# A change to a kernel

A Trainium2 kernel in raw Bass. Each change is traced through the code before it is run; then its result is given, and at the end why.

## The inputs

The reference program's inputs, by name, type and shape:

~~~text
x: float32 [8, 128, 128]
ctx_768: float32 [8, 128, 96]
mask_BxS_bf1: bool [8, 128]
mask_BxS2_bf1: bool [8, 128]
mask_BxS2_bk0: bool [8, 128]
L0_attn_Wq: float32 [128, 1024]
L0_attn_Wk: float32 [128, 1024]
L0_attn_Wv: float32 [128, 1024]
L0_attn_Wo: float32 [1024, 128]
L0_xattn_Wq: float32 [128, 512]
L0_xattn_Wk: float32 [96, 512]
L0_xattn_Wv: float32 [96, 512]
L0_xattn_Wout: float32 [512, 128]
L0_xattn_bout: float32 [128]
L0_ffn_router_w: float32 [8, 128]
L0_ffn_w1: float32 [8, 128, 512]
L0_ffn_b1: float32 [8, 512]
L0_ffn_w2: float32 [8, 512, 128]
L0_ffn_b2: float32 [8, 128]
L1_attn_Wq: float32 [16, 128, 64]
L1_attn_Wk: float32 [16, 128, 64]
L1_attn_Wv: float32 [16, 128, 64]
L1_attn_proj_w: float32 [128, 1024]
L1_attn_proj_b: float32 [128]
L1_xattn_Wq: float32 [128, 128]
L1_xattn_Wk: float32 [96, 128]
L1_xattn_Wv: float32 [96, 128]
L1_xattn_W_film_in: float32 [128, 256]
L1_xattn_b_film_in: float32 [256]
L1_xattn_W_film_out: float32 [128, 256]
L1_xattn_b_film_out: float32 [256]
L1_xattn_g_norm_in: float32 [128]
L1_xattn_b_norm_in: float32 [128]
L1_xattn_g_norm_out: float32 [128]
L1_xattn_b_norm_out: float32 [128]
L1_xattn_g_ffn: float32 [128]
L1_xattn_b_ffn: float32 [128]
L1_xattn_W1: float32 [128, 512]
L1_xattn_b1: float32 [512]
L1_xattn_W2: float32 [512, 128]
L1_xattn_b2: float32 [128]
L1_xattn_log_dt: float32 [128]
L1_xattn_A_re: float32 [128, 64]
L1_xattn_A_im: float32 [128, 64]
L1_xattn_C_re: float32 [128, 64]
L1_xattn_C_im: float32 [128, 64]
L1_xattn_D_skip: float32 [128]
L1_xattn_mod_gate: float32 []
L1_ffn_wqkv: float32 [2, 128, 1536]
L1_ffn_q_scale: float32 [2, 64]
L1_ffn_k_scale: float32 [2, 64]
L1_ffn_wo: float32 [2, 512, 128]
L1_ffn_ln_g: float32 [2, 128]
L1_ffn_ln_b: float32 [2, 128]
L1_ffn_w1: float32 [2, 128, 682]
L1_ffn_b1: float32 [2, 682]
L1_ffn_w2: float32 [2, 341, 128]
L1_ffn_b2: float32 [2, 128]
L2_attn_Wq: float32 [128, 128]
L2_attn_bq: float32 [128]
L2_attn_Wk: float32 [128, 128]
L2_attn_bk: float32 [128]
L2_attn_Wv: float32 [128, 128]
L2_attn_bv: float32 [128]
L2_attn_Wo: float32 [128, 128]
L2_attn_bo: float32 [128]
L2_attn_rel_k_emb: float32 [257, 8]
L2_attn_rel_v_emb: float32 [257, 8]
L2_xattn_Wq: float32 [128, 128]
L2_xattn_Wk: float32 [96, 128]
L2_xattn_Wv: float32 [96, 128]
L2_xattn_Wo: float32 [128, 128]
L2_ffn_gate_w: float32 [128, 8]
L2_ffn_w1: float32 [8, 128, 512]
L2_ffn_w2: float32 [8, 512, 128]
L3_attn_Wq_down: float32 [128, 1024]
L3_attn_Wk_down: float32 [128, 1024]
L3_attn_Wv_down: float32 [128, 1024]
L3_attn_Wq_up_c: float32 [64, 4]
L3_attn_Wq_up_e: float32 [64, 4]
L3_attn_Wk_up_c: float32 [64, 4]
L3_attn_Wk_up_e: float32 [64, 4]
L3_attn_Wv_up: float32 [64, 8]
L3_attn_Wc: float32 [128, 128]
L3_xattn_ln_x_g: float32 [96]
L3_xattn_ln_x_b: float32 [96]
L3_xattn_ln_l_g: float32 [128]
L3_xattn_ln_l_b: float32 [128]
L3_xattn_qn_g: float32 [64]
L3_xattn_kn_g: float32 [64]
L3_xattn_Wq: float32 [128, 128]
L3_xattn_Wkv: float32 [256, 96]
L3_xattn_Wlkv: float32 [256, 128]
L3_xattn_Wo: float32 [128, 128]
L3_xattn_bo: float32 [128]
L3_ffn_w_g: float32 [128, 8]
L3_ffn_c_fc: float32 [8, 128, 512]
L3_ffn_c_proj: float32 [8, 512, 128]
~~~

## The kernel

This version passes the check below. Parts that the changes do not touch are left out, as marked.

~~~python
import itertools
from contextlib import ExitStack
import numpy as np
import concourse.bass as bass
from concourse import mybir
LAYERS = (0, 1, 2, 3, 4, 5, 6, 7, 8, 9, 10, 11)
ALU = mybir.AluOpType
ACT = mybir.ActivationFunctionType
F32 = mybir.dt.float32
BF16 = mybir.dt.bfloat16
AX_X = mybir.AxisListType.X
ds = bass.ds
P = 128
B = 8
# ... lines 15 to 17 left out
BANK = 512
# ... lines 19 to 21 left out
    def __init__(self, sem, names, base=0):
        self.sem, self.names, self.now, self.base = sem, list(names), 0, base
# ... lines 24 to 42 left out
    def at(self, name, it=0):
        place = self.names.index(name)
        if isinstance(it, int) and it == self.last_turn:
            place -= sum(n in self.left_out for n in self.names[:place])
        return (it + 1) * len(self.names) + (self.base + place + 1)
# ... lines 48 to 59 left out
    def count(self, name):
        if name not in self.counts:
            self.counts[name] = Count(self.sem(name))
        self.counts[name].base = self.counts[name].raised
        return self.counts[name]
    def loop_marks(self, name, names, loops):
        count = self.count(name)
# ... lines 67 to 77 left out
        for _ in range(n):
# ... lines 79 to 81 left out
        for _ in range(n):
# ... lines 83 to 93 left out
        self.tensor, self.at = tensor, 0
# ... lines 95 to 106 left out
def layer_l0_xattn(core, tag, w):
    nc, ps, norm = core.nc, core.ps, NormInBlock(core, ready=2)
    next_norm = NormInBlock(core, earlier=norm)
    H, K = 8, 64
    CH = H * K // P
# ... lines 112 to 123 left out
    (ones_set, x_out, biased, filled, emptied, scores, tops, shifted, turned, exped, valued, inverse, normed, added) = (
        core.count(n) for n in (
            "ones_set", "x_out", "x_biased", "bank_filled", "bank_emptied", "attn_scores", "attn_tops", "attn_shifted",
            "attn_turned", "attn_exped", "attn_valued", "attn_inverse", "attn_normed", "attn_added"))
    TURNS = range(-1, B + 2)
    first = [("k", 0, 0), ("q", 0, 0), ("q", 0, 1)] + [("k", 0, i) for i in range(1, CH)]
# ... lines 130 to 306 left out
        self.sem, self.raised, self.base = sem, 0, 0
    def up(self, by=1):
        self.raised += by
        return by
    def at(self, n, by=1):
        return self.base + (n + 1) * by
class NormInBlock:
    EVENTS = ("stats", "aggr", "eps", "rstd", "xn", "turned")
    def __init__(self, core, src=None, out=None, earlier=None, ready=0):
        self.core, self.nc, self.ready = core, core.nc, ready
# ... lines 317 to 331 left out
        nc, core, half = self.nc, self.core, B // 2
# ... lines 333 to 342 left out
        core, half = self.core, B // 2
# ... lines 344 to 356 left out
        core, half = self.core, B // 2
# ... lines 358 to 369 left out
class SmallHeads:
# ... lines 371 to 373 left out
    def __init__(self, core, c, wo, more=None, o=None):
        self.core, self.nc, self.wo = core, core.nc, wo
# ... lines 376 to 436 left out
    def pe_back(self, pe, b, bank):
# ... lines 438 to 440 left out
        t.then_inc(self.back.sem, self.back.up())
# ... lines 442 to 482 left out
    def dve_norm(self, dve, b, bank):
        dve.wait_ge(self.back.sem, self.back.at(b))
# ... lines 485 to 530 left out
def layer_l2_xattn(core, tag, w):
    nc, ps, norm = core.nc, core.ps, NormInBlock(core, ready=1)
# ... lines 533 to 538 left out
        core.count(n) for n in ("ones_set", "keys_made", "values_made", "keys_out", "keys_read",
                                                "keys_out1", "values_out", "x_out", "queries_made", "queries_out"))
    keys_dve = core.count("moved")
    half = lambda h: slice(h * BANK, h * BANK + BANK)
    made = lambda bank: ps[bank][:, :].rearrange("p (b h d) -> p b h d", b=4, h=16)
    with nc.Block(tag, no_gpsimd_drain=True) as block:
# ... lines 545 to 594 left out
        def _(act):
# ... lines 596 to 607 left out
            for h in range(2):
                act.wait_ge(values_made.sem, values_made.at(h))
                nc.scalar.copy(sm.values_in(h), made(2 + h)).then_inc(values_out.sem, values_out.up())
# ... lines 611 to 632 left out
def layer_l3_attn(core, tag, w):
    nc, ps, norm = core.nc, core.ps, NormInBlock(core, ready=1)
    ahead = NormTwice(core, core.xn, earlier=norm)
    c = Carve(core.scratch)
    down = [w.take(8, P) for _ in range(3)]
# ... lines 638 to 643 left out
    (ones_set, eff_made, eff_out, x_out, made, rotated, k_summed, q_summed, keys_out, values_made, values_out) = (
        core.count(n) for n in ("ones_set", "eff_made", "eff_out", "x_out", "made", "rotated",
                                                "k_summed", "q_summed", "keys_out", "values_made", "values_out"))
# ... lines 647 to 651 left out
    with nc.Block(tag, no_gpsimd_drain=True) as block:
# ... lines 653 to 671 left out
        def _(pe):
            def effective(n):
                width = (32, 32, 16)[n]
# ... lines 675 to 678 left out
            def project(h, n):
                nc.tensor.matmul(ps[MADE_BANKS[h][n]][:, :], ORDER[n], core.xnT[:, half(h)], start=True, stop=True) \
                    .then_inc(made.sem, made.up())
# ... lines 682 to 761 left out
        def _(dve):
            norm.dve(dve)
            def rotate(h, n):
                name, table = (("k", cos), ("ks", sin), ("q", cos), ("qs", sin))[n]
                dve.wait_ge(made.sem, made.at(4 * h + n))
# ... lines 767 to 792 left out
class Route:
    BANK_OF_SCORES = 7
    def __init__(self, core, tag, c, w):
        self.core, self.nc, self.tag = core, core.nc, tag
# ... lines 797 to 799 left out
        self.picks, self.before = [c.take(B, 8) for _ in range(2)], [c.take(B, 8) for _ in range(2)]
# ... lines 801 to 803 left out
        at = 64 * n
# ... lines 805 to 807 left out
    def pe(self, pe):
        for b in range(B):
            mm = self.nc.tensor.matmul(self.scores()[:, b * 8:(b + 1) * 8], self.core.xnT[:, b * P:(b + 1) * P], self.wr,
                                       start=True, stop=True)
        mm.then_inc(self.scored.sem, self.scored.up())
# ... lines 813 to 837 left out
class RouteToPlaces(Route):
    CAP = int(2 * 1.25 * B * P // 8)
    CAP += CAP % 2
    FIRST, LAST = 2, 7
    TILES = -(-(LAST - FIRST) * CAP // P)
# ... lines 843 to 857 left out
        self.spots, self.row, self.given = c.take(2 * B, n), c.take(2 * B), c.take(2 * B)
        self.cleared, self.placed, self.sourced = (core.count(f"route_{n}") for n in ("cleared", "chosen", "gates"))
# ... lines 860 to 864 left out
    def pe_counts(self, pe, k):
# ... lines 866 to 868 left out
        mm = nc.tensor.matmul(counts, ones, self.before[k].rearrange("p b e -> p (b e)"), start=False, stop=(k == 0))
        if k == 1:
            mm = nc.tensor.matmul(self.by_batch(counts), ones, self.before[0][:, B - 1:B, :].broadcast_to([P, B, 8]),
                                  start=False, stop=True)
        mm.then_inc(self.counted.sem, self.counted.up())
# ... lines 874 to 919 left out
    def dve_given(self, dve):
# ... lines 921 to 924 left out
        nc.vector.tensor_reduce(self.given, self.spots, AX_X, ALU.add).then_inc(self.sourced.sem, self.sourced.up())
def expert_beside(buffer, width, e):
    at = width + 2 * BANK * e
    return buffer[:, at:at + BANK], buffer[:, at + BANK:at + 2 * BANK]
def mixture(core, tag, c, buffer, w1, w2, act_func, route, aside=None):
    nc, ps, x, norm = core.nc, core.ps, core.x, NormInBlock(core, ready=2)
    other = None if aside is None else NormInBlock(core, aside, aside, earlier=norm)
    ahead = NormInBlock(core, earlier=norm if other is None else other)
    E, HC = 8, 4
    UNITS, COUNTS_AT, ASIDE_AT = 2 * E, 2, 4
    UP_BANKS, Y_BANKS = (0, 1, 2, 3), (4, 5, 6)
    beside = [expert_beside(buffer, core.width[tag], e) for e in range(2)]
    wa, wb = [a for a, _ in beside], [b.rearrange("p (c d) -> p c d", c=HC) for _, b in beside]
    hT = [c.take(HC, BANK) for _ in range(2)]
    half = lambda h: slice(h * BANK, h * BANK + BANK)
    x_out, up_made, up_out, down_made, added = (core.count(n) for n in (
        "x_out", "expert_up", "expert_act", "expert_down", "expert_added"))
    loads = [core.count(f"expert_weights{s}") for s in range(2)]
    with nc.Block(tag, no_gpsimd_drain=True) as block:
        @block.sync
        def _(sp):
            for e in range(2, E):
                sp.wait_ge(down_made.sem, down_made.at(2 * (e - 2) + 1))
                load = loads[e % 2]
                sp.dma_start(wa[e % 2], w1[e]).then_inc(load.sem, load.up(16))
                sp.dma_start(wb[e % 2].rearrange("p c d -> p (c d)"), w2[e]).then_inc(load.sem, load.up(16))
# ... lines 951 to 960 left out
        def _(pe):
            def up(u):
                e, h = u // 2, u % 2
                if h == 0 and e < 2:
                    pe.wait_ge(core.expert_ahead[e], 32 * (EXPERTS_AHEAD.index(tag) + 1))
                elif h == 0:
                    pe.wait_ge(loads[e % 2].sem, loads[e % 2].at(e // 2 - 1, 32))
                for i in range(HC):
                    if u > 0:
                        pe.wait_ge(up_out.sem, up_out.at((u - 1) * HC + i))
                    nc.tensor.matmul(ps[UP_BANKS[i]][:, :], wa[e % 2][:, i * P:(i + 1) * P], core.xnT[:, half(h)],
                                     start=True, stop=True).then_inc(up_made.sem, up_made.up())
            def down(u):
                e, h = u // 2, u % 2
                pe.wait_ge(up_out.sem, up_out.at(u * HC + HC - 1))
                if u >= 3:
                    pe.wait_ge(added.sem, added.at(u - 3))
                for t in range(4):
                    for i in range(HC):
                        mm = nc.tensor.matmul(ps[Y_BANKS[u % 3]][:, t * P:(t + 1) * P], hT[h][:, i, t * P:(t + 1) * P],
                                              wb[e % 2][:, i, :], start=(i == 0), stop=(i == HC - 1))
                mm.then_inc(down_made.sem, down_made.up())
# ... lines 983 to 989 left out
            for u in range(1, UNITS + 1):
                if u < UNITS:
                    up(u)
                if u == COUNTS_AT:
                    route.pe_counts(pe)
                if u > 0:
                    down(u - 1)
            core.keep_clock(UP_BANKS[0], 1)
        @block.scalar
        def _(act):
            act.wait_ge(norm.turned.sem, norm.half(norm.turned, 0))
            nc.scalar.copy(core.xnT[:, half(0)], ps[Y_BANKS[0]][:, :]).then_inc(x_out.sem, x_out.up())
            core.load_table(act_func)
            for u in range(UNITS):
                if u == 1:
                    core.load_table(ACT.Exp)
                    route.act(act)
                    core.load_table(act_func)
                if u >= 2:
                    act.wait_ge(down_made.sem, down_made.at(u - 2))
                for i in range(HC):
                    act.wait_ge(up_made.sem, up_made.at(u * HC + i))
                    nc.scalar.activation(hT[u % 2][:, i, :], ps[UP_BANKS[i]][:, :], act_func) \
                        .then_inc(up_out.sem, up_out.up())
        @block.vector
        def _(dve):
# ... lines 1016 to 1018 left out
            nc.vector.tensor_copy(core.xnT[:, half(1)], ps[Y_BANKS[1]][:, :]).then_inc(x_out.sem, x_out.up())
            route.dve(dve)
            dve.wait_ge(route.done.sem, route.done.at(0))
            for u in range(UNITS):
                if u == ASIDE_AT and other is not None:
                    other.dve(dve)
                dve.wait_ge(down_made.sem, down_made.at(u))
                if u >= 2:
                    dve.wait_ge(added.sem, added.at(u - 2))
                for t in range(4):
                    b = u % 2 * 4 + t
                    v = nc.vector.scalar_tensor_tensor(
                        out=x[:, b, :], in0=ps[Y_BANKS[u % 3]][:, t * P:(t + 1) * P],
                        scalar=route.gates[:, u // 2, b:b + 1], in1=x[:, b, :], op0=ALU.mult, op1=ALU.add)
# ... lines 1033 to 1036 left out
def pe_logits(core, pe, tag, wr, done):
    pe.wait_ge(*core.w_loaded[tag])
    for b in range(B):
        mm = core.nc.tensor.matmul(core.ps[0][:, b * 8:(b + 1) * 8], core.xnT[:, b * P:(b + 1) * P], wr,
                                   start=True, stop=True)
    mm.then_inc(done.sem, done.up())
# ... lines 1043 to 1070 left out
def layer_l3_ffn(core, tag, w, w1, w2):
    nc, ps, x, norm = core.nc, core.ps, core.x, NormInBlock(core, out=core.rows[:, :, 0:D], ready=2)
    E, HC = 8, 4
    c = Carve(core.scratch)
    route = RouteToPlaces(core, tag, c, w)
    CAP, FIRST, LAST, TILES = route.CAP, route.FIRST, route.LAST, route.TILES
    dense = lambda experts: [(e, h) for e in experts for h in range(2)]
    jobs = dense(range(FIRST)) + [(LAST, 0)] + [(e, None) for e in range(FIRST, LAST)] + [(LAST, 1)]
# ... lines 1079 to 1084 stand in the diff
    wa = [a for a, _ in beside] + [wa_rest[:, e, :] for e in range(E - 2)]
    wb = [b.rearrange("p (c d) -> p c d", c=HC) for _, b in beside] + [wb_rest[:, e] for e in range(E - 2)]
    hT = [c.take(HC, BANK) for _ in range(2)]
    taken, takenT = c.take(TILES, D + 1), c.take(TILES * P)
    made, back, sent = c.take(TILES, D), c.take(2 * B, D), c.take(TILES)
    assert c.at <= SCRATCH - B * (D + 1)
    half = lambda h: slice(h * BANK, h * BANK + BANK)
    flat = lambda ap: ap.rearrange("p a b -> p (a b)")
    groups = [slice(g, min(g + 4, TILES)) for g in range(0, TILES, 4)]
    x_out, up_made, up_out, down_made, added, filled, emptied = (core.count(n) for n in (
        "x_out", "expert_up", "expert_act", "expert_down", "expert_added", "bank_filled", "bank_emptied"))
    load, summed = core.count("experts_loaded"), core.count("rows_summed")
# ... lines 1097 to 1103 stand in the diff
        t = s * CAP // P
        if s % 2:
            return [(0, HALF, t, HALF), (HALF, P, t + 1, 0), (HALF + P, P, t + 2, 0)]
        return [(0, P, t, 0), (P, P, t + 1, 0), (2 * P, HALF, t + 2, 0)]
    with nc.Block(tag, no_gpsimd_drain=True) as block:
        @block.sync
        def _(sp):
            for first, last in ((2, 5), (5, 8)):
                to, rest = slice(first - 2, last - 2), slice(first, last)
# ... lines 1113 to 1115 left out
            for n, count in enumerate((4, 4, 8)):
                sp.wait_ge(put[n].sem, put[n].at(0, 16 * count))
            for g, tiles in enumerate(groups):
                sp.dma_start(taken[:, tiles, :], core.taken_dram[tiles.start * P:tiles.stop * P, :]
                             .rearrange("(t p) d -> p t d", p=P)).then_inc(fetched[g].sem, fetched[g].up(16))
            sp.wait_ge(stored.sem, stored.at(0, 16 * TILES))
            for h in range(2):
                for k in range(2):
                    first = 1 + (B * k + 4 * h) * P
                    sp.dma_start(back[:, B * k + 4 * h:B * k + 4 * h + 4, :],
                                 core.made_dram[first:first + 4 * P, :].rearrange("(t p) d -> p t d", p=P)) \
                        .then_inc(returned[2 * h + k].sem, returned[2 * h + k].up(16))
            for h in range(2):
                four = slice(4 * h, 4 * h + 4)
                sp.wait_ge(summed.sem, summed.at(2 * h + 1))
                sp.dma_start(core.out[:, four, :], x[:, four, :]).then_inc(core.stored, 16)
        @block.gpsimd
        def _(pool):
            route.pool(pool)
# ... lines 1135 to 1137 left out
            nc.gpsimd.tensor_scalar(core.rows[:, :, D], route.tokens, 1.0, None, ALU.mult).then_inc(named.sem, named.up())
# ... lines 1139 to 1142 left out
            for k in range(2):
                pool.wait_ge(route.placed.sem, route.placed.at(k))
# ... lines 1145 to 1147 left out
                        pool.wait_ge(named_again.sem, named_again.at(b // 4))
                    to = put[2 if k else b // 4]
                    nc.gpsimd.indirect_dma_start(core.taken_dram, bass.IndirectOffsetOnAxis(core.places[:, n:n + 1], 0),
                                                 core.rows[:, b, :], None).then_inc(to.sem, to.up(16))
            pool.wait_ge(to_send.sem, to_send.at(0))
# ... lines 1153 to 1159 stand in the diff
        def _(pe):
            def up(j, chunks=range(HC)):
                e, h = jobs[j]
                if e < 2:
                    pe.wait_ge(core.expert_ahead[e], 32 * (EXPERTS_AHEAD.index(tag) + 1))
                else:
                    pe.wait_ge(load.sem, load.at(0, 64))
                tokens = takenT[:, (e - FIRST) * CAP:(e - FIRST) * CAP + CAP] if h is None else core.xnT[:, half(h)]
                for i in chunks:
                    if j > 0:
                        pe.wait_ge(up_out.sem, up_out.at((j - 1) * HC + i))
                    nc.tensor.matmul(ps[UP_BANKS[i]][:, 0:N(j)], wa[e][:, i * P:(i + 1) * P], tokens,
                                     start=True, stop=True).then_inc(up_made.sem, up_made.up())
            def down(j):
                e, h = jobs[j]
                pe.wait_ge(up_out.sem, up_out.at(j * HC + HC - 1))
# ... lines 1176 to 1185 stand in the diff
                if g == 0:
                    pe.wait_ge(route.done.sem, route.done.at(0))
                elif g == 1:
                    pe.wait_ge(added.sem, added.at(A - 3))
                else:
# ... lines 1191 to 1194 left out
            norm.pe(pe, 0, Y_BANKS[0])
            pe.wait_ge(x_out.sem, x_out.at(0))
            up(0, range(2))
            norm.pe(pe, 1, Y_BANKS[1])
# ... lines 1199 to 1201 left out
            route.pe(pe)
            for j in range(1, A):
                up(j)
                if j < 3:
                    route.pe_counts(pe, j - 1)
                down(j - 1)
            down(A - 1)
            turn(0)
            turn(1)
# ... lines 1211 to 1221 stand in the diff
            act.wait_ge(norm.turned.sem, norm.half(norm.turned, 0))
            nc.scalar.copy(core.xnT[:, half(0)], ps[Y_BANKS[0]][:, :]).then_inc(x_out.sem, x_out.up())
            core.load_table(ACT.Gelu)
            def empty(g):
                act.wait_ge(filled.sem, filled.at(g))
# ... lines 1227 to 1229 left out
            for j in range(len(jobs)):
                if j == 1:
                    core.load_table(ACT.Exp)
                    route.act(act)
                    core.load_table(ACT.Gelu)
                if j == A:
                    empty(0)
                    empty(1)
                if j in (A + 1, A + 2):
                    empty(1 + j - A)
                if j >= 2:
                    act.wait_ge(down_made.sem, down_made.at(j - 2))
                for i in range(HC):
# ... lines 1243 to 1254 stand in the diff
                    half_at, full_at = (0, P) if (j - A) % 2 else (2 * P, 0)
                    nc.vector.tensor_copy(flat(made[:, full_tile:full_tile + 2, :]), bank[:, full_at:full_at + 2 * P])
                    v = nc.vector.tensor_copy(made[part:part + HALF, half_tile, :],
                                              bank[part:part + HALF, half_at:half_at + P])
                else:
                    if j >= 2:
                        dve.wait_ge(added.sem, added.at(j - 2 if j < A else 3))
                    for t in range(4):
                        b = 4 * h + t
                        v = nc.vector.scalar_tensor_tensor(
# ... lines 1265 to 1279 stand in the diff
                nc.vector.tensor_scalar(column, column, float(B * P), None, ALU.add) \
                    .then_inc(named_again.sem, named_again.up())
            norm.dve(dve)
            dve.wait_ge(norm.turned.sem, norm.half(norm.turned, 1))
            dve.wait_ge(x_out.sem, x_out.at(0))
            nc.vector.tensor_copy(core.xnT[:, half(1)], ps[Y_BANKS[1]][:, :]).then_inc(x_out.sem, x_out.up())
            route.dve(dve)
            dve.wait_ge(route.done.sem, route.done.at(0))
# ... lines 1288 to 1290 left out
            for j in range(1, A):
                add(j)
            route.dve_given(dve)
            for g in range(4):
                dve.wait_ge(fetched[g].sem, fetched[g].at(0, 16))
            route.link(nc.vector.scalar_tensor_tensor(out=sent, in0=taken[:, :, D], scalar=0.5, in1=route.idle,
                                                      op0=ALU.is_lt, op1=ALU.mult))
            route.link(nc.vector.tensor_tensor(sent, sent, taken[:, :, D], ALU.add))
            nc.vector.tensor_copy(core.sources[:, :], sent).then_inc(to_send.sem, to_send.up())
            for j in range(A, len(jobs)):
                add(j)
# ... lines 1302 to 1309 stand in the diff
    CAP = int(P * 2.0 / E) + 1
    N = B * CAP
    PARTS = ((0, 3), (3, 6), (6, 8))
    c = Carve(core.scratch)
    wr, b1, b2, tri, order = w.take(E), w.take(E, HC), w.take(E), w.take(P), w.take(CAP)
    placed, scored = w.take(B, E, CAP), w.take(B, E, CAP)
    given = [w.take(B, P)[0:CAP * (last - first)] for first, last in PARTS]
    wa, wb = c.take(E, HC * P), c.take(E, HC, D)
    taken, yT = c.take(E, B, CAP), c.take(B, E, CAP)
    hT = [c.take(HC, N) for _ in range(2)]
# ... lines 1320 to 1322 left out
    UP_BANKS, DOWN_BANKS, TURN_BANK, OUT_BANKS = (0, 1, 2), (3, 4), 5, (6, 7)
    half = lambda h: slice(h * BANK, h * BANK + BANK)
    flat = lambda ap: ap.rearrange("p a b -> p (a b)")
    (chain, logits_done, shifted, exp_done, ready, turned, chosen, back, masked, counted, x_out, found,
     weighed, gathered, copied, up, gelu, down, down_out, filled, emptied, spread, added) = (
        core.count(n) for n in (
            "route_chain", "route_logits", "route_shifted", "route_exp", "route_by_token", "route_by_expert",
            "route_chosen", "route_gates", "route_picks", "route_counts", "x_out", "attn_tops",
            "attn_shifted", "attn_scores", "qk_out", "attn_projected", "attn_exped", "attn_valued", "attn_outs",
            "bank_filled", "bank_emptied", "attn_turned", "attn_added"))
    weights_loaded = [core.count(f"expert_weights{n}") for n in range(2)]
    turns = [("given", k, h) for k in range(3) for h in range(2)] + [("out", k, h) for k in range(3) for h in range(2)]
    at = {1: {0: turns[0], 1: turns[1]}, 2: {0: turns[2], 1: turns[3]}, 3: {0: turns[4], 1: turns[5]},
          5: {0: turns[6], 1: turns[7]}, 7: {0: turns[8], 1: turns[9]}, 9: {0: turns[10], 1: turns[11]}}
    spread_at = {6: 0, 8: 1, 10: 2}
    with nc.Block(tag, no_gpsimd_drain=True) as block:
        @block.sync
        def _(sp):
            for n in range(2):
                four, load = slice(4 * n, 4 * n + 4), weights_loaded[n]
                sp.dma_start(wa[:, four, :], w1[four].rearrange("e p f -> p e f")).then_inc(load.sem, load.up(16))
                sp.dma_start(wb[:, four].rearrange("p e c d -> p e (c d)"), w2[four].rearrange("e p f -> p e f")) \
                    .then_inc(load.sem, load.up(16))
        @block.gpsimd
        def _(pool):
            for h in range(2):
                norm.pool(pool, h)
            pool.wait_ge(weighed.sem, weighed.at(3))
            conv_kernels(core, pool, 2)
        @block.tensor
        def _(pe):
# ... lines 1354 to 1367 left out
            nc.tensor.transpose(ps[1][0:64, 0:P], flat(prob), core.ident[:, :]).then_inc(turned.sem, turned.up())
            core.keep_clock(2, 2)
            pe.wait_ge(chosen.sem, chosen.at(0))
            nc.tensor.transpose(ps[2][:, 0:64], left, core.ident[0:64, 0:64]).then_inc(back.sem, back.up())
            pe.wait_ge(masked.sem, masked.at(0))
            nc.tensor.matmul(ps[3][:, 0:64], tri, flat(mask), start=True, stop=True).then_inc(counted.sem, counted.up())
# ... lines 1374 to 1383 left out
            def turn(task):
# ... lines 1385 to 1388 left out
                first, last = PARTS[k]
                if kind == "given":
                    pe.wait_ge(weighed.sem, weighed.at(2 * h + 1))
                else:
                    pe.wait_ge(down_out.sem, down_out.at(last - 1))
                for i in range(4):
                    src = (scored if kind == "given" else yT)[:, 4 * h + i, first:last, :].rearrange("p e c -> p (e c)")
# ... lines 1396 to 1398 left out
            for e in range(E + 3):
# ... lines 1400 to 1420 left out
                if 1 <= e <= E:
# ... lines 1422 to 1427 left out
                    m.then_inc(down.sem, down.up())
# ... lines 1429 to 1431 left out
        def _(act):
# ... lines 1433 to 1442 left out
            for e in range(E):
                if e >= 2:
                    act.wait_ge(down.sem, down.at(e - 2))
# ... lines 1446 to 1451 left out
        def _(dve):
# ... lines 1453 to 1467 left out
            dve.wait_ge(back.sem, back.at(0))
            nc.vector.tensor_copy(flat(mask), ps[2][:, 0:64]).then_inc(masked.sem, masked.up())
# ... lines 1470 to 1477 left out
            for n in range(B // 2):
                dve.wait_ge(found.sem, found.at(n))
                nc.vector.tensor_tensor(spots[1][:, by_two(n), :], spots[0][:, by_two(n), :], spread_out(prob, n),
                                        ALU.mult).then_inc(weighed.sem, weighed.up())
# ... lines 1482 to 1492 left out
            for e in range(E + 2):
                if e in at:
                    empty(at[e][0])
                if 1 <= e <= E:
                    dve.wait_ge(down.sem, down.at(e - 1))
# ... lines 1498 to 1506 left out
def layer_l0_attn(core, tag, w):
    nc, ps, norm = core.nc, core.ps, NormInBlock(core)
    ahead = NormInBlock(core, earlier=norm)
    CH, K = 8, 64
# ... lines 1511 to 1513 left out
    ek, ekT, us, gg, mm = c.take(CH, P), c.take(CH * P), c.take(CH * P), c.take(CH, D), c.take(D)
# ... lines 1515 to 1520 left out
     sums_act, heads_made, inverse, scaled, joined, joined_out, projected, added) = (
        core.count(n) for n in (
            "x_out", "keys_out1", "keys_out", "keys_made", "attn_tops", "attn_exped", "attn_turned", "qk_out",
            "exped_left", "queries_made", "queries_out", "attn_shifted", "attn_scores", "attn_inverse", "attn_normed",
            "attn_valued", "attn_outs", "attn_projected", "attn_added"))
    with nc.Block(tag, no_gpsimd_drain=True) as block:
# ... lines 1527 to 1603 left out
        def _(act):
# ... lines 1605 to 1620 left out
            for s in range(B + 1):
# ... lines 1622 to 1629 left out
                if 0 <= s - 1 < B:
                    act.wait_ge(joined.sem, joined.at(s - 1))
                    nc.scalar.copy(mm, ps[G_BANKS[0]][:, 0:D]).then_inc(joined_out.sem, joined_out.up())
# ... lines 1633 to 1677 left out
def layer_l1_attn(core, tag, w):
    nc, ps, norm = core.nc, core.ps, NormInBlock(core)
# ... lines 1680 to 1697 left out
     copied, valued, outs, added) = (
        core.count(n) for n in (
            "x_out", "bank_filled", "bank_emptied", "attn_back", "v_stored", "v_loaded0", "v_loaded1",
            "attn_scores", "attn_tops", "attn_exped", "attn_inverse", "attn_normed", "attn_turned",
            "attn_shifted", "attn_valued", "attn_outs", "attn_added"))
# ... lines 1703 to 1717 left out
    for count, names in ((emptied, [n for n in order if not by_dve(n)]), (emptied_dve, [n for n in order if by_dve(n)])):
        emptied_by.update((name, (count.sem, count.at(n))) for n, name in enumerate(names))
    def placed(u, m, src):
        dst, first, scale = (qT, 4 * (m - 4), K ** -0.5) if m < 8 else (kT, 4 * (m - 8), 1.0)
        return (dst[:, u % 2, :, :].rearrange("p s (t i) -> p s t i", i=H)[:, :, :, first:first + 4],
                src[:, :].rearrange("p (i s t) -> p s t i", i=4, t=8), scale)
    with nc.Block(tag, no_gpsimd_drain=True) as block:
# ... lines 1725 to 1739 left out
        def _(pool):
            for h in range(2):
                norm.pool(pool, h)
            for n in TURNS:
                if 0 <= n + 1 < STEPS:
                    for i in range(2):
                        part = prob[:, (n + 1) % 2, 4 * i:4 * i + 4, :]
# ... lines 1747 to 1758 left out
        def _(pe):
# ... lines 1760 to 1765 left out
            def project(u, m):
# ... lines 1767 to 1771 left out
                else:
                    weight, first = (wq, 4 * (m - 4)) if m < 8 else (wk, 4 * (m - 8))
# ... lines 1774 to 1783 left out
            for n in TURNS:
# ... lines 1785 to 1808 left out
                if 0 <= n + 2 < STEPS:
                    u, first = (n + 2) // 4, (n + 2) % 4 * 4
# ... lines 1811 to 1897 left out
        def _(dve):
# ... lines 1899 to 1903 left out
            for n in TURNS:
# ... lines 1905 to 1922 left out
                for u, m in projections(n):
                    if by_dve(("in", u, m)):
# ... lines 1925 to 1932 left out
                        else:
                            out, src, scale = placed(u, m, src)
# ... lines 1935 to 1944 left out
    def __init__(self, core, out, earlier=None, ready=0):
        super().__init__(core, out=out, earlier=earlier, ready=ready)
        self.first, self.chained = core.count("norm_first"), core.count("chained")
    def pool(self, pool, h):
        core, tt, rows = self.core, self.nc.gpsimd.tensor_tensor, slice(B // 2 * h, B // 2 * (h + 1))
# ... lines 1950 to 1961 left out
def layer_l3_xattn(core, tag, w):
    nc, ps = core.nc, core.ps
# ... lines 1964 to 1983 left out
    flat = lambda ap: ap.rearrange("p a b -> p (a b)")
# ... lines 1985 to 1989 left out
     inverse, divided, turned_out, outT, projected, added) = (
        core.count(n) for n in (
            "ones_set", "qk_turned", "keys_out1", "keys_made", "values_made", "values_out", "squared", "reduced",
            "summed", "rooted", "united", "turned_half", "keys_out", "x_out", "x_biased", "qk_made", "made_squared",
            "made_reduced", "made_clamped", "made_rooted", "added_half", "keys_read", "queries_out", "queries_made",
            "qk_out", "attn_scores", "attn_tops", "attn_shifted", "attn_turned", "attn_exped", "attn_valued",
            "attn_inverse", "attn_normed", "attn_turned_out", "attn_outT", "attn_projected", "attn_added"))
    TURNS = range(-2, STEPS + 1)
    with nc.Block(tag, no_gpsimd_drain=True) as block:
# ... lines 1999 to 2018 left out
        def _(pe):
# ... lines 2020 to 2033 left out
            def make(s):
# ... lines 2035 to 2043 left out
                t.then_inc(made.sem, made.up())
# ... lines 2045 to 2120 left out
        def _(act):
# ... lines 2122 to 2142 left out
            for s in TURNS:
# ... lines 2144 to 2150 left out
                if 0 <= s + 2 < STEPS:
                    act.wait_ge(made.sem, made.at(s + 2))
# ... lines 2153 to 2157 left out
                if s == -1:
                    for n in range(2):
                        act.wait_ge(keys_turned.sem, keys_turned.at(n))
                        nc.scalar.activation(kT[:, in_half(n), 0:P], ps[n][:, :].rearrange("p (b t) -> p b t", b=4),
                                             ACT.Copy, scale=gk).then_inc(keys_out.sem, keys_out.up())
                if 0 <= s - 1 < STEPS:
                    act.wait_ge(turned_out.sem, turned_out.at(s - 1))
                    nc.scalar.copy(flat(oT), ps[7][:, 0:2 * P]).then_inc(outT.sem, outT.up())
                if 0 <= s < STEPS:
                    for h in range(H):
                        act.wait_ge(turned.sem, turned.at(2 * s + h))
                        nc.scalar.activation(prob[:, h, :, :], ps[2 + h][:, :].rearrange("p (n t) -> p n t", n=4), ACT.Exp,
                                             scale=K ** -0.5) \
# ... lines 2171 to 2242 left out
    nc, ps, norm = core.nc, core.ps, NormInBlock(core, ready=2)
# ... lines 2244 to 2255 left out
    after = sm.shift.rearrange("p n k -> p (n k)")
# ... lines 2257 to 2272 left out
        core.count(n) for n in ("ones_set", "x_out", "queries_made", "keys_made", "values_made",
                                "queries_out", "keys_read", "keys_out", "values_out", "rel_made", "rel_out_act",
                                "rel_out_dve", "x_biased", "relv_made", "relv_turned", "relv_normed"))
# ... lines 2276 to 2490 left out
def layer_l1_ffn(core, tag, w):
# ... lines 2492 to 2494 left out
    CHUNKS = len(WIDTHS)
# ... lines 2496 to 2498 left out
    GATED_BANKS, DOWN_BANK = (((0, 1), (2, 3), (0, 1)), ((2, 3), (6, 7), (2, 3))), (5, 1)
# ... lines 2500 to 2508 left out
    gl, hT = c.take(2, BANK), [c.take(CHUNKS, BANK) for _ in range(2)]
# ... lines 2510 to 2523 left out
    flat = lambda ap: ap.rearrange("p b d -> p (b d)")
# ... lines 2525 to 2537 left out
    with nc.Block(tag, no_gpsimd_drain=True) as block:
        @block.gpsimd
        def _(pool):
# ... lines 2541 to 2569 left out
            def add_bias(d, h):
                pool.wait_ge(xn_made.sem, xn_made.at(2 * (8 * d + 4 * h + 3) + 1))
                part = res[:, in_half(h), :]
                nc.gpsimd.tensor_tensor(part, part, b2[d].unsqueeze(1).broadcast_to([P, B // 2, D]), ALU.add) \
                    .then_inc(biased.sem, biased.up())
                if d == DEPTH - 1:
                    pool.wait_ge(biased.sem, biased.at(DEPTH + 2 * h))
                    xs = core.x[:, in_half(h), :]
                    nc.gpsimd.tensor_tensor(xs, xs, part, ALU.add).then_inc(biased.sem, biased.up())
            for d in range(DEPTH):
                for s in range(-2, B):
# ... lines 2581 to 2585 left out
                    if s + 2 < B:
                        pool.wait_ge(summed.sem, summed.at(g + 2))
# ... lines 2588 to 2595 left out
        def _(pe):
# ... lines 2597 to 2692 left out
            def up(d, h, i):
                n, m = chunk_at(d, h, i), WIDTHS[i]
                if n >= 2:
                    pe.wait_ge(gated.sem, gated.at(n - 2))
                pe.wait_ge(taken.sem, taken.at(hand_at(d, (5, 8)[h])))
                for part in range(2):
                    mm = nc.tensor.matmul(ps[GATED_BANKS[h][i][part]][0:m, :],
                                          w1[d][:, part * HID + i * P:part * HID + i * P + m], xn2T[:, half(h)],
                                          start=True, stop=True)
                mm.then_inc(up_made.sem, up_made.up())
            def down(d, h):
                pe.wait_ge(gated.sem, gated.at(chunk_at(d, h, CHUNKS - 1)))
                for t in range(4):
                    for i, m in enumerate(WIDTHS):
                        mm = nc.tensor.matmul(ps[DOWN_BANK[h]][:, t * P:(t + 1) * P], hT[h][0:m, i, t * P:(t + 1) * P],
                                              w2[d][0:m, i, :], start=(i == 0), stop=(i == CHUNKS - 1))
                mm.then_inc(down_made.sem, down_made.up())
# ... lines 2710 to 2713 left out
            for d in range(DEPTH):
# ... lines 2715 to 2751 left out
                last = 8 * d + 7
# ... lines 2753 to 2765 left out
        def _(act):
# ... lines 2767 to 2790 left out
            def scale(g):
# ... lines 2792 to 2811 left out
            for d in range(DEPTH):
# ... lines 2813 to 2848 left out
                last = 8 * d + 7
# ... lines 2850 to 2863 left out
        def _(dve):
# ... lines 2865 to 2934 left out
            for d in range(DEPTH):
# ... lines 2936 to 2975 left out
                last = 8 * d + 7
# ... lines 2977 to 3027 left out
def conv_kernels(core, pool, part):
    nc, s = core.nc, core.ssm
    N, R, S = SSM, TAPS, SEGMENTS
# ... lines 3031 to 3094 left out
def top_attention(core, tag, c, spare, toe, wq, wk, wv, film, film_bias, gate, g_in, b_in, u, scale_out, shift_out):
# ... lines 3096 to 3120 left out
    LAST = B - 1
    TURNS = range(-1, B + 2)
    FILM_BANKS = (4, 5, 6)
    with nc.Block(tag, no_gpsimd_drain=True) as block:
# ... lines 3125 to 3134 left out
        def _(pool):
# ... lines 3136 to 3147 left out
            for h in range(2):
                norm.wait_xn(pool, B // 2 * h + B // 2 - 1)
                part = u[:, in_half(h), :]
# ... lines 3151 to 3247 left out
        def _(act):
# ... lines 3249 to 3264 left out
            def take_film(b, n):
                bank = ps[FILM_BANKS[b % 3]]
                scale, shift = ((film_in[:, 0, :], film_in[:, 1, :]), (scale_out[:, b, :], shift_out[:, b, :]))[n]
# ... lines 3268 to 3329 left out
        def _(dve):
# ... lines 3331 to 3355 left out
            step, last = Link(dve, last_steps), e_left[LAST % 2]
# ... lines 3357 to 3370 left out
def state_space_out(core, tag, c, toe, u, scale_out, shift_out, w1, w2, b1, b2, gf, bf, g_out, b_out):
    nc, ps = core.nc, core.ps
    GROUPS, HC = D // 16, 4
    mid = NormInBlock(core, c.take(B, D), core.xn)
    y = mid.src
    last = NormInBlock(core, u, core.xn, earlier=mid)
# ... lines 3377 to 3759 left out
~~~

## The check

Each version is built for the chip and then run in the instruction-level simulator with its race detector on. The run must end, and the outputs must be finite and agree with the reference within bounds. A version can fail by a data race, a semaphore race, a deadlock, NaN or inf, wrong values, a read of memory that it has not written, or a refusal by the build. The simulator fills memory that was never written with NaN and refuses most reads of bytes that still belong to an earlier tile.

## Change 1, to the kernel above

~~~diff
--- before.py
+++ after.py
@@ -1079,6 +1079,7 @@
     A, Z = 2 * FIRST + 1, 2 * FIRST + 1 + LAST - FIRST
     UP_BANKS, Y_BANKS = (0, 1, 2, 3), (4, 5, 6)
     TURN_BANKS = (7, Y_BANKS[A % 3], 7, 7)
+    PART_BANKS = (Y_BANKS[(Z - 1) % 3], 7, Y_BANKS[(Z - 2) % 3])
     HALF = P // 2
     wa_rest, wb_rest = c.take(E - 2, HC * P), c.take(E - 2, HC, D)
     beside = [expert_beside(w.tensor, core.width[tag], e) for e in range(2)]
@@ -1097,7 +1098,8 @@
     put, stored = [core.count(f"rows_put{n}") for n in range(3)], core.count("rows_stored")
     fetched = [core.count(f"rows_fetched{g}") for g in range(4)]
     returned = [core.count(f"rows_returned{n}") for n in range(4)]
-    named, named_again, to_send = (core.count(n) for n in ("rows_named", "rows_named_again", "rows_to_send"))
+    named, named_again, to_send, part_made, part_out, weighed = (core.count(n) for n in (
+        "rows_named", "rows_named_again", "rows_to_send", "part_made", "part_out", "rows_weighed"))
     N = lambda j: BANK if jobs[j][1] is not None else CAP
     def pieces(j):
         s = j - A
@@ -1153,7 +1155,10 @@
             for t in range(TILES):
                 last = min((t * P + P - 1) // CAP, LAST - FIRST - 1)
                 n = min(P, (LAST - FIRST) * CAP - t * P)
-                pool.wait_ge(added.sem, added.at(A + last))
+                if last == LAST - FIRST - 1 and t < TILES - 1:
+                    pool.wait_ge(part_out.sem, part_out.at(t - pieces(Z - 1)[0][2]))
+                else:
+                    pool.wait_ge(added.sem, added.at(A + last))
                 nc.gpsimd.indirect_dma_start(core.made_dram, bass.IndirectOffsetOnAxis(core.sources[0:n, t:t + 1], 0),
                                              made[0:n, t, :], None).then_inc(stored.sem, stored.up(16))
         @block.tensor
@@ -1176,10 +1181,16 @@
                 if j >= 3:
                     pe.wait_ge(added.sem, added.at(j - 3))
                 for n, (t, width, _, part) in enumerate([(P * t, P, 0, 0) for t in range(4)] if h is not None else pieces(j)):
+                    out = ps[Y_BANKS[j % 3]][part:part + width, n * P:(n + 1) * P]
+                    if j == Z - 1:
+                        out = ps[PART_BANKS[n]][0:width, 0:P]
+                        if n == 2:
+                            pe.wait_ge(added.sem, added.at(j - 1))
                     for i in range(HC):
-                        mm = nc.tensor.matmul(ps[Y_BANKS[j % 3]][part:part + width, n * P:(n + 1) * P],
-                                              hT[j % 2][:, i, t:t + width], wb[e][:, i, :],
+                        mm = nc.tensor.matmul(out, hT[j % 2][:, i, t:t + width], wb[e][:, i, :],
                                               start=(i == 0), stop=(i == HC - 1))
+                    if j == Z - 1 and n < 2:
+                        mm.then_inc(part_made.sem, part_made.up())
                 mm.then_inc(down_made.sem, down_made.up())
             def turn(g):
                 pe.wait_ge(fetched[g].sem, fetched[g].at(0, 16))
@@ -1211,11 +1222,13 @@
             for j in range(A, len(jobs) + 1):
                 if j < Z:
                     pe.wait_ge(emptied.sem, emptied.at(((j - A + 1) * CAP - 1) // (4 * P)))
+                if j == Z:
+                    down(j - 1)
                 if j < len(jobs):
                     up(j)
                 if j in (A, A + 1):
                     turn(2 + j - A)
-                if j > A:
+                if j > A and j != Z:
                     down(j - 1)
         @block.scalar
         def _(act):
@@ -1243,12 +1256,27 @@
                     act.wait_ge(up_made.sem, up_made.at(j * HC + i))
                     nc.scalar.activation(hT[j % 2][:, i, 0:N(j)], ps[UP_BANKS[i]][:, 0:N(j)], ACT.Gelu) \
                         .then_inc(up_out.sem, up_out.up())
+            act.wait_ge(route.sourced.sem, route.sourced.at(0))
+            for h in range(2):
+                act.wait_ge(returned[2 * h + 1].sem, returned[2 * h + 1].at(0, 16))
+                for n in range(B + 4 * h, B + 4 * h + 4):
+                    nc.scalar.activation(back[:, n, :], back[:, n, :], ACT.Copy, scale=route.given[:, n:n + 1]) \
+                        .then_inc(weighed.sem, weighed.up())
         @block.vector
         def _(dve):
             def add(j):
                 e, h = jobs[j]
+                bank = ps[Y_BANKS[j % 3]]
+                if j == Z - 1:
+                    for n, (_, width, tile, _) in enumerate(pieces(j)):
+                        if n < 2:
+                            dve.wait_ge(part_made.sem, part_made.at(n))
+                        else:
+                            dve.wait_ge(down_made.sem, down_made.at(j))
+                        nc.vector.tensor_copy(made[0:width, tile, :], ps[PART_BANKS[n]][0:width, 0:P]) \
+                            .then_inc(part_out.sem, part_out.up())
+                    return
                 dve.wait_ge(down_made.sem, down_made.at(j))
-                bank = ps[Y_BANKS[j % 3]]
                 if h is None:
                     _, _, half_tile, part = pieces(j)[0 if (j - A) % 2 else 2]
                     full_tile = pieces(j)[1][2] - (0 if (j - A) % 2 else 1)
@@ -1265,15 +1293,16 @@
                             out=x[:, b, :], in0=bank[:, t * P:(t + 1) * P], scalar=route.gates[:, e, b:b + 1],
                             in1=x[:, b, :], op0=ALU.mult, op1=ALU.add)
                 v.then_inc(added.sem, added.up())
-            def take_back(h, k):
-                dve.wait_ge(returned[2 * h + k].sem, returned[2 * h + k].at(0, 16))
-                if k == 1:
-                    dve.wait_ge(summed.sem, summed.at(2 * h))
+            def take_back(h):
+                half_of = lambda ap, first: flat(ap[:, first + 4 * h:first + 4 * h + 4, :])
+                dve.wait_ge(returned[2 * h].sem, returned[2 * h].at(0, 16))
                 for b in range(4 * h, 4 * h + 4):
-                    n = B * k + b
-                    v = nc.vector.scalar_tensor_tensor(out=x[:, b, :], in0=back[:, n, :], scalar=route.given[:, n:n + 1],
+                    v = nc.vector.scalar_tensor_tensor(out=x[:, b, :], in0=back[:, b, :], scalar=route.given[:, b:b + 1],
                                                        in1=x[:, b, :], op0=ALU.mult, op1=ALU.add)
                 v.then_inc(summed.sem, summed.up())
+                dve.wait_ge(summed.sem, summed.at(2 * h))
+                dve.wait_ge(weighed.sem, weighed.at(4 * h + 3))
+                nc.vector.tensor_tensor(half_of(x, 0), half_of(x, 0), half_of(back, B), ALU.add)                     .then_inc(summed.sem, summed.up())
             def name_again(h):
                 dve.wait_ge(put[h].sem, put[h].at(0, 64))
                 column = core.rows[:, 4 * h:4 * h + 4, D]
@@ -1302,8 +1331,7 @@
             dve.wait_ge(route.sourced.sem, route.sourced.at(0))
             dve.wait_ge(added.sem, added.at(Z))
             for h in range(2):
-                for k in range(2):
-                    take_back(h, k)
+                take_back(h)
 def layer_l0_ffn(core, tag, w, w1, w2):
     nc, ps, norm = core.nc, core.ps, NormInBlock(core, ready=2)
     E, HC = 8, 4
~~~

### Trace

1. The diff in order.
 - `PART_BANKS` is added beside `TURN_BANKS`.
 - Semaphores `part_made`, `part_out` and `weighed` are added.
 - The Pool loop that sends `made` takes a `part_out` wait for some tiles.
 - PE `down(j)` gets a special output for `j == Z - 1` and increments `part_made`.
 - The PE tail loop moves `down(Z - 1)` ahead of `up(Z)`.
 - ACT gains a tail scaling `back[:, 8:16, :]` by `route.given`, counted on `weighed`.
 - DVE `add(j)` gets a branch for `j == Z - 1` that counts on `part_out` and returns.
 - `take_back(h)` merges the two `k` passes, and its callers change.

2. Constants. CAP = int(2·1.25·1024//8) = 320. `FIRST, LAST = 2, 7`, so TILES = ceil(1600/128) = 13. A = 5 and Z = 10. `jobs` has 4 dense entries, then (7,0) at index 4, experts 2..6 at indices 5..9, and (7,1) at index 10: 11 jobs. `PART_BANKS` = (Y_BANKS[0], 7, Y_BANKS[2]) = (4, 7, 6). `pieces(9)`: s = 4, t = 10, giving (0,128,10,0), (128,128,11,0), (256,64,12,0).

3. PE `down(9)`, banks. Is each bank free when written?
 - Bank 4, n = 0: last held by job 6, and `added.at(j - 3)` = at(6) is waited.
 - Bank 7, n = 1: last held by `turn(3)`. Before `up(9)`, PE waits `emptied.at((5·320-1)//512)` = at(3), and ACT empties group 3 in turn, so the bank is drained.
 - Bank 6, n = 2: held by job 8, and `added.at(j - 1)` = at(8) is waited, which is value 9 above the base. DVE raises it once each for jobs 0..8, so it can be met.

 Job 10 uses bank 5, last held by job 7, under `added.at(7)`. The outputs are [128,128], [128,128] and [64,128] in fp32, each within one 2 KiB bank, each group starting with `start=(i == 0)`. All three are ordered.

4. PE loop order. At j = 9: the `emptied` wait, `up(9)`, `down(8)`. At j = 10: `down(9)`, then `up(10)`. At j = 11: `down(10)`, the only action. Does `down(9)` before `up(10)` block anything? It needs `up_out.at(39)`, the ACT output of job 9, which waits `down_made.at(7)`, raised at j = 8. ACT job 10 waits `down_made.at(8)`, raised at j = 9. In `down(9)` the n = 2 wait needs DVE's `add(8)`, which needs only `down(8)`. No cycle lies here. `down_made` still rises once per job, for job 9 on the last matmul of n = 2, and `part_made` rises at n = 0 and 1.

5. DVE `add(9)`. It waits `part_made.at(0)`, copies bank 4 to `made[0:128, 10, :]`, waits `part_made.at(1)`, copies bank 7 to tile 11, waits `down_made.at(9)`, and copies bank 6 to `made[0:64, 12, :]`. Each copy carries `part_out.up()`, so `part_out` ends at 3. Then comes `return`. The function's only increment of `added` is the last line, `v.then_inc(added.sem, added.up())`, after that return. So does job 9 still raise `added`? No printed line in the branch does so.

6. Count of `added` above its base. `at(n)` is `self.base + (n + 1) * by`, so at(n) means n + 1 rises. Jobs 0..4 give 5, jobs 5..8 give 4 more for 9, job 9 gives 0, job 10 gives 1: total 10. Before the change the total was 11, which fits the old final wait `added.at(Z)` = 11 and the one-per-job indexing in `added.at(j - 3)`. Lines 1288 to 1290, where job 0 must be done, are left out, but a spare rise there would shift every such index, so it is not assumed.

7. Waits on `added` against that count.
 - `add(10)` itself waits `added.at(3)` = 4, which is met.
 - Pool: t = 9 gives (1152+127)//320 = 3, so it uses `added.at(8)` = 9, met. For t = 10 and 11, last = 4 and t < 12, so it waits `part_out.at(0)` and `part_out.at(1)`, met by the matching copies. For t = 12 it waits `added.at(9)` = 10. Job 9 does not supply the tenth rise, but `add(10)` on the same DVE queue does. Tile 12's copy was issued earlier on that queue, which the Trainium skill describes as strict FIFO. The send is late but not stuck.
 - DVE after its loop: `dve.wait_ge(added.sem, added.at(Z))` = 11. The count stands at 10.

8. Can anything raise the eleventh? The increment of `added` is in DVE's `add`, and the loop `for j in range(A, len(jobs))` has ended at j = 10. The waiter is DVE itself, so nothing behind the wait can run. PE, ACT and Pool show no rise of `added` in this layer. The value stays at base + 10 and the wait never passes.

9. Consequences. `take_back` is never reached, so `summed` stays at 0. SP, after its `returned` loads, stops at `summed.at(1)`, and the final stores of `core.out` never start. ACT's tail is not blocked: `route.sourced` came from `dve_given`, `returned` follows `stored` at 16·13, which Pool reaches, and `weighed` rises 8 times. That leaves DVE stuck alone, with SP behind it.

10. Remaining hunks. ACT scales `back[:, 8..11]` after `returned[1]` and `back[:, 12..15]` after `returned[3]`: the matching k = 1 loads. `scale=route.given[:, n:n + 1]` is a [P,1] SBUF operand, legal for ScalarE. `take_back(h)` waits `returned[2h]`, then `summed.at(2h)` and `weighed.at(4h + 3)` before adding; `summed` would rise twice per half, so SP's `summed.at(2h + 1)` would match. In-place add of `x` has identical input and output addresses. Nothing here fails before the stall.

11. Weighing. Banks 4, 7 and 6 and the tile sends are ordered, so no earlier race is visible. The certain fault, on every schedule, is the missing `added` rise for job 9: DVE waits for 11 and only 10 come. The forecast is that the run stops in a deadlock at `added.at(Z)`.

Verdict before the run: it deadlocks (chance of passing: 3 in 100).

### Result

The version deadlocked.

~~~text
DeadlockException: Deadlock detected!
simulate(): machine quiescent with 5 timeline(s) still parked — deadlock:
  Core 0: DVE is stuck at I-14162 (EventSemaphore, just before kernel.py:1300): expert_added (Sem218) is 26 and must be >= 27. Everything found on this core that adds to it has run; DVE I-14159 (TensorScalarPtr, kernel.py:1292) is the last in program order.
  Core 0: PL is stuck at I-14195 (EventSemaphore, just after kernel.py:1162): barrier_Pool_Activation_PE_DVE_SP_gather (Sem96) is 2 and must be >= 4. ACT I-14205 (EventSemaphore) would add 1, but comes 2 instructions after I-14188, where ACT is stuck; 5 more instructions would add to it.
  Core 0: ACT is stuck at I-14188 (EventSemaphore): barrier_Pool_Activation_PE_DVE_SP_release (Sem97) is 0 and must be >= 1. PL I-14196 (EventSemaphore, just after kernel.py:1162) would add 4, but comes 1 instruction after I-14195, where PL is stuck; 1 more instruction would add to it.
  Core 0: SP is stuck at I-13400 (DMACopy, kernel.py:1133): rows_summed (Sem229) is 0 and must be >= 2. DVE I-14166 (TensorScalarPtr, kernel.py:1300) would add 1, but comes 4 instructions after I-14162, where DVE is stuck; 3 more instructions would add to it.
  Core 0: PE is stuck at I-14190 (EventSemaphore): barrier_Pool_Activation_PE_DVE_SP_release (Sem97) is 0 and must be >= 1. PL I-14196 (EventSemaphore, just after kernel.py:1162) would add 4, but comes 1 instruction after I-14195, where PL is stuck; 1 more instruction would add to it.
~~~

## Trying a fix

Steps 5 to 8 found it: `expert_added` is `added`, base 16, so 26 is ten rises and 27 is `added.at(Z)`. Job 9 must supply the missing rise; tile 12's copy should, since Pool's wait `added.at(A + last)` needs that very copy, so lowering waits is worse.

~~~diff
--- before.py
+++ after.py
@@ -1274,6 +1274,7 @@
                         else:
                             dve.wait_ge(down_made.sem, down_made.at(j))
+                        ended = part_out if n < 2 else added
                         nc.vector.tensor_copy(made[0:width, tile, :], ps[PART_BANKS[n]][0:width, 0:P]) \
-                            .then_inc(part_out.sem, part_out.up())
+                            .then_inc(ended.sem, ended.up())
                     return
                 dve.wait_ge(down_made.sem, down_made.at(j))
~~~

Job 9 again gives the tenth rise and job 10 the eleventh, so `added.at(Z)` passes and Pool sends tile 12 on its own copy. `part_out` now ends at 2, which is all that tiles 10 and 11 wait for. The remaining risk is the code behind the stall, `take_back` with its merged addition, which has not yet run; its `summed` and `weighed` counts match the waits. Chance of passing: 88 in 100.

The patched version passed the check.

The passing run confirms that job 9's missing rise was the fault: DVE gets past `added.at(Z)`, and the merged `take_back` behind it runs to correct outputs, though the patched version was not run on a chip. The patch cures the fault. It adds no wait and keeps the early sends of tiles 10 and 11, so no part of the change is given up.

## Why change 1 failed

A counted wait passes only if the program holds as many rises as it asks for. The rule comes from `at(n)`, which is `self.base + (n + 1) * by`, and from the deadlock message. Before the change every job left `add(j)` through the line that raises `added`, so job number and count agreed.

A chip would hang as well (not run): the Trainium skill's page on debugging hangs lists unsatisfiable semaphore waits as a usual cause.

The trace in hindsight. Steps 5 to 8 decide it, and they hold.

Step 9 is false in "That leaves DVE stuck alone, with SP behind it": five timelines are parked, PE, ACT and Pool among them, at barrier waits that come after their own work. Its claim that SP stops at `summed.at(1)` is confirmed by the message.

Step 7's claim that Pool's send of tile 12 is not stuck is confirmed too, since Pool stands at the barrier. Step 6 declined to assume a spare rise in the left-out lines by job 0, and the message bears that out.

The bank orders of step 3 and the counts of step 10 met no complaint when the patched version ran to its end.

To carry over. When a change takes away a rise of a shared counter on any path, as an early return before the raising line does, recount that counter against every `at(n)` that waits on it, especially a wait for the total.
